# A change to a kernel

A Trainium2 kernel in Tile for eight cores. Each change is traced through the code before it is run; then its result is given, and at the end why.

## The inputs

From the reference program:

~~~python
kernel_name = 'mk_sandwich_d1_jaxref_r8_426251'
~~~

The reference program's inputs, by name, type and shape, before any split over the cores:

~~~text
L0_attn_x: bfloat16 [32, 256, 128]
L0_attn_Wq: bfloat16 [128, 128]
L0_attn_bq: bfloat16 [128]
L0_attn_Wk: bfloat16 [128, 128]
L0_attn_bk: bfloat16 [128]
L0_attn_Wv: bfloat16 [128, 128]
L0_attn_bv: bfloat16 [128]
L0_attn_Wo: bfloat16 [128, 128]
L0_attn_bo: bfloat16 [128]
L0_attn_gamma: bfloat16 [128]
L0_attn_beta: bfloat16 [128]
L0_ffn_gate_w: bfloat16 [8, 128]
L0_ffn_w_gate: bfloat16 [8, 512, 128]
L0_ffn_w_up: bfloat16 [8, 512, 128]
L0_ffn_w_down: bfloat16 [8, 128, 512]
~~~

## The kernel

This version passes the check below.

~~~python
import numpy as np
from concourse import mybir
AF = mybir.ActivationFunctionType
ALU = mybir.AluOpType
f32 = mybir.dt.float32
bf = mybir.dt.bfloat16
X = mybir.AxisListType.X
P = 128
NB = 4
S = 256
D = 128
H = 16
E = 8
EPS = 1e-5
ALL8 = ("core_a", "core_b", "hbm")
RG = [list(range(8))]
def input_shard_spec():
    return {
        "L0_attn_x": (ALL8, None, None),
        "L0_ffn_w_gate": (ALL8, None, None),
        "L0_ffn_w_up": (ALL8, None, None),
        "L0_ffn_w_down": (ALL8, None, None),
    }
def _constants():
    pos = np.arange(S, dtype=np.float32)[:, None]
    div = np.exp(np.arange(0, D, 2, dtype=np.float32) * (-np.log(10000.0) / D)).astype(np.float32)
    pe = np.zeros((S, D), np.float32)
    pe[:, 0::2] = np.sin(pos * div)
    pe[:, 1::2] = np.cos(pos * div)
    pe = pe.reshape(P, 2, D)
    peT = pe.transpose(2, 1, 0).reshape(P, S)
    ident = np.eye(P, dtype=np.float32)
    q = np.arange(P)
    msk = (((q[:, None] % 32) // 8) == np.arange(4)[None, :]).astype(np.float32)
    sgn = np.where(q < 32, 1.0, -1.0).astype(np.float32)[:, None]
    ini = np.where(q < 32, 0.0, 65.0).astype(np.float32)[:, None]
    first = np.concatenate([ident, peT, msk, sgn, ini], axis=1).astype(np.float32)
    iota = np.broadcast_to(np.arange(1, 65, dtype=np.float32)[:, None], (64, E)).reshape(1, 512)
    iota = np.broadcast_to(iota, (P, 512))
    second = np.concatenate([pe.reshape(P, S), iota], axis=1).astype(np.float32)
    return np.ascontiguousarray(first), np.ascontiguousarray(second)
def kernel(tc, ins, outs):
    nc = tc.nc
    V, A, G, T = nc.vector, nc.scalar, nc.gpsimd, nc.tensor
    x_d = ins["L0_attn_x"]
    out_d = outs[0]
    c1, c2 = _constants()
    c1_d = nc.inline_tensor(c1, name="consts1")
    c2_d = nc.inline_tensor(c2, name="consts2")
    from contextlib import ExitStack
    with ExitStack() as es:
        cp = es.enter_context(tc.sbuf_pool(name="cp", bufs=1))
        wp = es.enter_context(tc.sbuf_pool(name="wp", bufs=2))
        psc = es.enter_context(tc.psum_pool(name="psc", bufs=2))
        pbk = es.enter_context(tc.psum_pool(name="pbk", bufs=1))
        halves = []
        for i in range(4):
            bank = pbk.tile([P, 512], f32, name=f"bank{i}")
            halves += [bank[:, 0:256], bank[:, 256:512]]
        turn = {}
        def mmt(ring, dtype=f32):
            i = turn.get(ring, 0)
            turn[ring] = i + 1
            h = halves[ring[i % len(ring)]]
            return h if dtype == f32 else h.bitcast(dtype)
        R_PV = (0, 1)
        R_PU = (2, 3)
        R_PRE = (4, 5)
        R_CH = (4, 5)
        R_RT = (6, 7)
        R_GT = (0, 1, 2, 3)
        R_PY = (6, 7, 4, 5)
        xs = [cp.tile([P, 2, D], bf, name=f"x{b}") for b in range(NB)]
        cst = cp.tile([P, 390], f32, name="cst")
        cst2 = cp.tile([P, 768], f32, name="cst2")
        wqkvo = cp.tile([P, 4, D], bf, name="wqkvo")
        bcg = cp.tile([P, 3, D], bf, name="bcg")
        bcol = cp.tile([P, 4], bf, name="bcol")
        gw = cp.tile([E, D], bf, name="gw")
        wex = cp.tile([P, 3, 512], bf, name="wex")
        def ldx(eng, b):
            eng.dma_start(out=xs[b][:].rearrange("p j d -> p (j d)"),
                          in_=x_d[b, :, :].rearrange("(p j) d -> p (j d)", j=2))
        def ldw(eng, i):
            eng.dma_start(out=wqkvo[:, i, :], in_=ins["L0_attn_" + ("Wq", "Wk", "Wv", "Wo")[i]][:, :])
        def ldb(eng, i):
            with nc.allow_non_contiguous_dma(reason="bias column"):
                eng.dma_start(out=bcol[:, i:i + 1], in_=ins["L0_attn_" + ("bq", "bk", "bv")[i]][:].unsqueeze(1))
        ldx(nc.sync, 0)
        nc.scalar.dma_start(out=cst[:], in_=c1_d[:, :])
        ldw(nc.sync, 0)
        ldw(nc.scalar, 1)
        ldb(nc.sync, 0)
        ldb(nc.scalar, 1)
        ldw(nc.sync, 2)
        ldx(nc.sync, 1)
        ldx(nc.sync, 2)
        ldx(nc.sync, 3)
        ldb(nc.sync, 2)
        ldw(nc.sync, 3)
        nc.sync.dma_start(out=cst2[:], in_=c2_d[:, :])
        for i, n in enumerate(("gamma", "beta", "bo")):
            nc.sync.dma_start(out=bcg[:, i, :], in_=ins["L0_attn_" + n][:].partition_broadcast(P))
        nc.sync.dma_start(out=wex[:, 0, :], in_=ins["L0_ffn_w_gate"][0].rearrange("(p i) d -> p (i d)", i=4))
        nc.sync.dma_start(out=wex[:, 1, :], in_=ins["L0_ffn_w_up"][0].rearrange("(p i) d -> p (i d)", i=4))
        nc.sync.dma_start(out=wex[:, 2, :], in_=ins["L0_ffn_w_down"][0])
        nc.sync.dma_start(out=gw[:], in_=ins["L0_ffn_gate_w"][:, :])
        idf = cst[:, 0:128]
        peT = cst[:, 128:384]
        kmsk = cst[:, 384:388]
        sgn = cst[:, 388:389]
        ini = cst[:, 389:390]
        pe = cst2[:, 0:256].rearrange("p (j d) -> p j d", j=2)
        epst = cp.tile([P, 1], f32, name="epst")
        V.memset(epst[:], EPS)
        mhalf = cp.tile([P, 8], f32, name="mhalf")
        G.memset(mhalf[:], -0.5)
        ones = cp.tile([64, P], f32, name="ones")
        G.memset(ones[:], 1.0)
        bcol32 = cp.tile([P, 2], f32, name="bcol32")
        wo32 = cp.tile([P, D], f32, name="wo32")
        gb = cp.tile([P, 2, D], f32, name="gb")
        idb = cp.tile([P, P], bf, name="idb")
        iota = cp.tile([P, 64, E], bf, name="iota")
        pe2 = cp.tile([P, 2, D], f32, name="pe2")
        bvb = cp.tile([P, P], bf, name="bvb")
        bo2 = cp.tile([P, D], f32, name="bo2")
        gwT = cp.tile([P, E], f32, name="gwT")
        def consts_a():
            G.tensor_copy(bcol32[:, 0:1], bcol[:, 0:1])
            G.tensor_copy(bcol32[:, 1:2], bcol[:, 1:2])
        def consts_b():
            yield 0
            G.tensor_copy(idb[:], idf)
            G.tensor_copy(bvb[:], bcol[:, 2:3].to_broadcast([P, P]))
            pbo = mmt(R_PRE)
            T.matmul(pbo[:, 0:D], bvb[:], wqkvo[:, 3, :], start=True, stop=True)
            V.tensor_tensor(bo2[:], pbo[:, 0:D], bcg[:, 2, :], op=ALU.add)
            G.tensor_tensor(pe2[:], pe, bo2[:].unsqueeze(1).to_broadcast([P, 2, D]), op=ALU.add)
        def consts_c():
            yield 0
            G.tensor_copy(wo32[:], wqkvo[:, 3, :])
            G.tensor_copy(gb[:], bcg[:, 0:2, :])
            G.tensor_copy(iota[:].rearrange("p j e -> p (j e)"), cst2[:, 256:768])
            pgw = mmt(R_PRE, bf)
            T.transpose(pgw[:, 0:E], gw[:], idb[0:E, 0:E])
            V.tensor_copy(gwT[:], pgw[:, 0:E])
        def rstd_of(mv, n, name, act):
            r = wp.tile([P, n], f32, name=name)
            if act:
                A.activation(r[:], mv[:, :, 1], AF.Ln, bias=epst[:])
                A.activation(r[:], r[:], AF.Exp, scale=-0.5)
            else:
                G.tensor_scalar(r[:], mv[:, :, 1], EPS, None, op0=ALU.add)
                G.tensor_tensor(r[:], r[:], mhalf[:, 0:n], op=ALU.pow)
            return r
        def stats(src, name, act=False):
            n = len(src)
            st = wp.tile([P, n, 6], f32, name=name + "st")
            mv = wp.tile([P, n, 2], f32, name=name + "mv")
            for i, s in enumerate(src):
                V.bn_stats(st[:, i, :], s)
            for i, s in enumerate(src):
                V.bn_aggr(mv[:, i, :], st[:, i, :])
            return mv, rstd_of(mv, n, name + "r", act)
        def neg_mr(mv, r, n, name):
            nm = wp.tile([P, n], f32, name=name)
            V.scalar_tensor_tensor(nm[:], mv[:, :, 0], -1.0, r[:], op0=ALU.mult, op1=ALU.mult)
            return nm
        hres, pvs = [None] * NB, [None] * NB
        vaug = [None] * NB
        for b in range(NB):
            vaug[b] = cp.tile([P, 2, H, 32], bf, name=f"va{b}")
            V.memset(vaug[b][:], 0.0)
            V.memset(vaug[b][:, :, :, 8:9], 1.0)
        qT = [cp.tile([P, S], bf, name=f"q{b}") for b in range(NB)]
        kT = [cp.tile([P, 4, S], bf, name=f"k{b}") for b in range(NB)]
        xn = [cp.tile([P, 2, D], f32, name=f"xn{b}") for b in range(NB)]
        def ln1():
            mv, r = stats([xs[0][:, j, :] for j in range(2)], "l1a", act=False)
            nm = neg_mr(mv, r, 2, "l1an")
            A.activation(xn[0][:, 0, :], xs[0][:, 0, :], AF.Identity, scale=r[:, 0:1], bias=nm[:, 0:1])
            V.tensor_scalar(xn[0][:, 1, :], xs[0][:, 1, :], mv[:, 1, 0:1], r[:, 1:2], op0=ALU.subtract, op1=ALU.mult)
        def ln1b():
            mv, r = stats([xs[b][:, j, :] for b in range(1, NB) for j in range(2)], "l1b")
            nm = neg_mr(mv, r, 6, "l1bn")
            for b in range(1, NB):
                for j in range(2):
                    i = (b - 1) * 2 + j
                    G.tensor_scalar(xn[b][:, j, :], xs[b][:, j, :], r[:, i:i + 1], nm[:, i:i + 1], op0=ALU.mult, op1=ALU.add)
        def resid(b):
            hr = cp.tile([P, 2, D], f32, name=f"hr{b}")
            G.tensor_tensor(hr[:], xn[b][:], pe2[:], op=ALU.add)
            hres[b] = hr
        def pre(b):
            R_PRE = (4, 5, 6, 7) if b == 0 else (4, 5)
            ph = mmt(R_PRE)
            for j in range(2):
                T.transpose(ph[:, j * P:(j + 1) * P], xn[b][:, j, :], idf)
            hT = wp.tile([P, S], bf, name="hT")
            V.tensor_tensor(hT[:], ph[:, 0:S], peT, op=ALU.add)
            yield 1
            pk = mmt(R_PRE)
            T.matmul(pk[:, 0:S], wqkvo[:, 1, :], hT[:], start=True, stop=True)
            pq = mmt(R_PRE)
            T.matmul(pq[:, 0:S], wqkvo[:, 0, :], hT[:], start=True, stop=True)
            if b == 0:
                A.activation(qT[b][:], pq[:, 0:S], AF.Identity, bias=bcol32[:, 0:1])
                for g in range(4):
                    V.tensor_scalar(kT[b][:, g, :], pk[:, 0:S], bcol32[:, 1:2], kmsk[:, g:g + 1], op0=ALU.add, op1=ALU.mult)
            else:
                kc = wp.tile([P, S], bf, name="kc")
                V.tensor_scalar(kc[:], pk[:, 0:S], bcol32[:, 1:2], None, op0=ALU.add)
                V.tensor_scalar(qT[b][:], pq[:, 0:S], bcol32[:, 0:1], None, op0=ALU.add)
                for g in range(4):
                    V.tensor_scalar(kT[b][:, g, :], kc[:], kmsk[:, g:g + 1], None, op0=ALU.mult)
            yield 1
            pv = mmt(R_PRE)
            for j in range(2):
                T.matmul(pv[:, j * D:(j + 1) * D], hT[:, j * P:(j + 1) * P], wqkvo[:, 2, :], start=True, stop=True)
            V.tensor_copy(vaug[b][:, :, :, 0:8], pv[:, 0:S].rearrange("p (j h e) -> p j h e", j=2, h=H))
        scale = float(1.0 / np.sqrt(8.0))
        def run(gen):
            for _ in gen:
                pass
        def scores(i):
            b, g, rp = i // 8, i // 2 % 4, i % 2
            sc = psc.tile([P, 2, 2, S], f32, name="sc", tag="sc")
            for t in range(2):
                for hh in range(2):
                    r = 32 * (2 * rp + hh)
                    T.matmul(sc[:, hh, t, :], kT[b][r:r + 32, g, t * P:(t + 1) * P],
                             qT[b][r:r + 32, :], start=True, stop=True)
            pt = ptp.tile([P, 2, 2, S], bf, name="pt")
            A.activation(pt[:].rearrange("p a t s -> p (a t s)"), sc[:].rearrange("p a t s -> p (a t s)"),
                         AF.Exp, scale=scale)
            return pt
        pvs = {}
        def values(i, pt):
            b, g, rp = i // 8, i // 2 % 4, i % 2
            if rp == 0:
                pvs[i // 2] = mmt(R_PV)
            pv = pvs[i // 2]
            for t in range(2):
                for hh in range(2):
                    r = 2 * rp + hh
                    T.matmul(pv[32 * r:32 * r + 32, :], vaug[b][:, t, 4 * r + g, :], pt[:, hh, t, :],
                             start=(t == 0), stop=(t == 1), skip_group_check=True)
            if rp == 1:
                oU = wp.tile([P, S], f32, name="oU")
                V.tensor_copy(oU[:], pv[:])
                pvs[i // 2] = oU
        def normalise(k):
            b, g = k // 4, k % 4
            oU = pvs[k]
            pu = mmt(R_PU)
            for j in range(2):
                T.transpose(pu[:, j * P:(j + 1) * P], oU[:, j * P:(j + 1) * P], idf)
            puv = pu[:].rearrange("p (j r c) -> p j r c", j=2, r=4)
            rin = wp.tile([P, 2, 4], f32, name="rin")
            V.reciprocal(rin[:], puv[:, :, :, 8])
            V.tensor_tensor(os_[b][:, :, :, g, :], puv[:, :, :, 0:8], rin[:].unsqueeze(3).to_broadcast([P, 2, 4, 8]), op=ALU.mult)
        os_ = [cp.tile([P, 2, 4, 4, 8], f32, name=f"o{b}") for b in range(NB)]
        ptp = es.enter_context(tc.sbuf_pool(name="ptp", bufs=4))
        r2m, zbs, x1 = [None] * NB, [None] * NB, [None] * NB
        logs = [None] * NB
        def chain(b, lg, bi, act=False):
            po = mmt(R_CH)
            for j in range(2):
                T.transpose(po[:, j * P:(j + 1) * P], os_[b][:, j].rearrange("p r g e -> p (r g e)"), idf)
            oT = wp.tile([P, S], f32, name="oT")
            (A.copy if act else V.tensor_copy)(oT[:], po[:, 0:S])
            yield 1
            py = mmt(R_CH)
            for j in range(2):
                T.matmul(py[:, j * D:(j + 1) * D], oT[:, j * P:(j + 1) * P], wo32[:], start=True, stop=True)
            y = wp.tile([P, 2, D], f32, name="y")
            V.tensor_tensor(y[:].rearrange("p j d -> p (j d)"), py[:, 0:S], hres[b][:].rearrange("p j d -> p (j d)"), op=ALU.add)
            mv, r = stats([y[:, j, :] for j in range(2)], "l2", act)
            w = wp.tile([P, 2, D], f32, name="w")
            for j in range(2):
                V.scalar_tensor_tensor(w[:, j, :], y[:, j, :], mv[:, j, 0:1], gb[:, 0, :], op0=ALU.subtract, op1=ALU.mult)
                V.scalar_tensor_tensor(w[:, j, :], w[:, j, :], r[:, j:j + 1], gb[:, 1, :], op0=ALU.mult, op1=ALU.add)
            mv2, r2 = stats([w[:, j, :] for j in range(2)], "l3", act)
            c = cp.tile([P, 2], f32, name=f"c{b}")
            V.tensor_tensor(c[:], mv2[:, :, 0], r2[:], op=ALU.mult)
            r2m[b] = c
            xx = cp.tile([P, 2, D], f32, name=f"x1{b}")
            for j in range(2):
                V.scalar_tensor_tensor(xx[:, j, :], w[:, j, :], r2[:, j:j + 1], xs[b][:, j, :], op0=ALU.mult, op1=ALU.add)
            x1[b] = xx
            mv3, r3 = stats([xx[:, j, :] for j in range(2)], "l4", act)
            z = wp.tile([P, 2, D], f32, name="z")
            for j in range(2):
                V.tensor_scalar(z[:, j, :], xx[:, j, :], mv3[:, j, 0:1], r3[:, j:j + 1], op0=ALU.subtract, op1=ALU.mult)
            zb = cp.tile([P, 2, D], bf, name=f"zb{b}")
            G.tensor_copy(zb[:], z[:])
            zbs[b] = zb
            yield 8
            pz = mmt(R_CH)
            for j in range(2):
                T.transpose(pz[:, j * P:(j + 1) * P], z[:, j, :], idf)
            zT = wp.tile([P, S], f32, name="zT")
            (A.copy if act else V.tensor_copy)(zT[:], pz[:, 0:S])
            yield 1
            pl = mmt(R_CH)
            for j in range(2):
                T.matmul(pl[:, j * E:(j + 1) * E], zT[:, j * P:(j + 1) * P], gwT[:], start=True, stop=True)
            V.tensor_copy(lg[:, :, bi, :], pl[:, 0:2 * E].rearrange("p (j e) -> p j e", j=2))
        affs = [cp.tile([P, 2, 4, E], f32, name=f"aff{i}") for i in range(2)]
        for t in affs:
            G.memset(t[:], 0.0)
        wall = cp.tile([P, 8, 1536], bf, name="wall")
        def weights():
            wT = cp.tile([P, 1536], bf, name="wT")
            for m in range(3):
                pw = mmt(R_RT, bf)
                for i in range(4):
                    src = wex[:, m, i * 128:(i + 1) * 128] if m < 2 else wex[:, m, :].rearrange("p (q i) -> p i q", i=4)[:, i, :]
                    T.transpose(pw[:, i * P:(i + 1) * P], src, idb[:])
                yield 2
                V.tensor_copy(wT[:, m * 512:(m + 1) * 512], pw[:, 0:512])
            with tc.collective(replica_groups=RG, shared_outs=[wall[:]], sems=1) as cc:
                inc = cc.remote_dma_broadcast_einops(wall[:], wT[:], remote_sem=cc.sems[0], repeat="R p f -> S p R f")
                cc.wait_inc(cc.sems[0], inc, acquire=[wall[:]])
        res = {}
        def router(bs, lg, gi):
            n = len(bs)
            m = wp.tile([P, 2, n], f32, name="rm")
            V.tensor_reduce(m[:], lg[:], axis=X, op=ALU.max)
            e = wp.tile([P, 2, n, E], f32, name="re")
            V.tensor_tensor(e[:], lg[:], m[:].unsqueeze(3).to_broadcast([P, 2, n, E]), op=ALU.subtract)
            A.activation(e[:], e[:], AF.Exp)
            V.tensor_reduce(m[:], e[:], axis=X, op=ALU.add)
            V.reciprocal(m[:], m[:])
            aff = affs[gi]
            V.tensor_tensor(aff[:, :, 0:n, :], e[:], m[:].unsqueeze(3).to_broadcast([P, 2, n, E]), op=ALU.mult)
            affb = wp.tile([P, 2, n, E], bf, name="affb")
            G.tensor_copy(affb[:], aff[:, :, 0:n, :])
            yield 2
            pa = mmt(R_RT)
            T.transpose(pa[0:64, 0:P], aff[:].rearrange("p j b e -> p (j b e)"), idf)
            aT = wp.tile([64, P], f32, name="aT")
            V.tensor_copy(aT[:], pa[0:64, 0:P])
            wk = wp.tile([64, P], f32, name="wk")
            m8 = wp.tile([64, 65], f32, name="m8")
            V.memset(m8[:, 0:1], 3.0e38)
            cur = aT
            for it in range(8):
                V.max(m8[:, 1 + 8 * it:9 + 8 * it], cur[:])
                if it < 7:
                    V.match_replace(wk[:], m8[:, 1 + 8 * it:9 + 8 * it], cur[:], -1e30)
                    cur = wk
            mb = wp.tile([32, 65], f32, name="mb")
            V.tensor_copy(mb[:], m8[32:64, ::-1])
            V.tensor_tensor(mb[:], m8[0:32, :], mb[:], op=ALU.min)
            thr = wp.tile([64, 1], f32, name="thr")
            V.tensor_reduce(thr[0:32, :], mb[:], axis=X, op=ALU.max)
            V.tensor_copy(thr[32:64, :], thr[0:32, :])
            msk = wp.tile([64, P], f32, name="msk")
            V.tensor_scalar(msk[:], aT[:], thr[:], sgn[0:64], op0=ALU.is_ge, op1=ALU.mult)
            cum = wp.tile([64, P], f32, name="cum")
            V.tensor_tensor_scan(cum[:], ones[:], msk[:], ini[0:64], op0=ALU.mult, op1=ALU.add)
            posT = wp.tile([64, P], f32, name="posT")
            V.scalar_tensor_tensor(posT[:], aT[:], thr[:], cum[:], op0=ALU.is_ge, op1=ALU.mult)
            yield 9
            pp = mmt(R_RT)
            T.transpose(pp[:, 0:64], posT[:], idf[0:64, 0:64])
            pos = wp.tile([P, 2, 4, E], bf, name="pos")
            V.tensor_copy(pos[:].rearrange("p j b e -> p (j b e)"), pp[:, 0:64])
            xin = cp.tile([P, E, n, 64], bf, name=f"xin{gi}")
            GT = cp.tile([P, 2, E, P], bf, name=f"GT{gi}")
            ohs = {}
            for bi, b in enumerate(bs):
                for j in range(2):
                    oh = ohp.tile([P, 64, E], bf, name="oh")
                    V.tensor_tensor(oh[:], iota[:], pos[:, j, bi, :].unsqueeze(1).to_broadcast([P, 64, E]), op=ALU.is_equal)
                    ohs[b, j] = oh
                for hf in range(2):
                    px = mmt(R_RT)
                    for j in range(2):
                        T.matmul(px[:], zbs[b][:, j, :], ohs[b, j][:, 32 * hf:32 * hf + 32, :].rearrange("p j e -> p (j e)"),
                                 start=(j == 0), stop=(j == 1))
                    (A.copy if hf else V.tensor_copy)(xin[:, :, bi, 32 * hf:32 * hf + 32], px[:].rearrange("p (k e) -> p e k", e=E))
            gs = cp.tile([P, E], f32, name=f"gs{gi}")
            def late():
                pg = mmt(R_GT)
                for bi, b in enumerate(bs):
                    for ee in range(E):
                        for j in range(2):
                            T.matmul(pg[64 * bi:64 * bi + 64, ee:ee + 1], ohs[b, j][:, :, ee], affb[:, j, bi, ee:ee + 1],
                                     start=(j == 0), stop=(j == 1))
                V.tensor_copy(gs[:], pg[:, 0:E])
                for j in range(2):
                    for hf in range(2):
                        pT = mmt(R_GT, bf)
                        for bi, b in enumerate(bs):
                            for e4 in range(4):
                                T.transpose(pT[64 * bi:64 * bi + 64, e4 * P:(e4 + 1) * P], ohs[b, j][:, :, 4 * hf + e4], idb[:])
                        A.copy(GT[:, j, 4 * hf:4 * hf + 4].rearrange("p e s -> p (e s)"), pT[:])
            res[gi] = (xin, GT, gs, late)
        ohp = es.enter_context(tc.sbuf_pool(name="ohp", bufs=8))
        def ffn(bs, xin, GT, gs, late, gi):
            n = len(bs)
            W = n * 64
            ysb = cp.tile([P, E, D], bf, name=f"ysb{gi}")
            py = None
            for ee in range(E):
                if ee == 1:
                    late()
                gu = psc.tile([P, 2, 4, W], f32, name="gu", tag="sc")
                for m in range(2):
                    for i in range(4):
                        T.matmul(gu[:, m, i, :], wall[:, ee, m * 512 + i * 128:m * 512 + (i + 1) * 128],
                                 xin[:, ee].rearrange("p b k -> p (b k)"), start=True, stop=True)
                sg = wp.tile([P, 4, W], bf, name="sg")
                A.activation(sg[:], gu[:, 0], AF.Silu)
                hh = wp.tile([P, 4, W], bf, name="hh")
                V.tensor_tensor(hh[:], sg[:], gu[:, 1], op=ALU.mult)
                if ee % 2 == 0:
                    py = mmt(R_PY)
                for i in range(4):
                    T.matmul(py[0:W, (ee % 2) * D:(ee % 2 + 1) * D], hh[:, i, :], wall[:, ee, 1024 + i * 128:1024 + (i + 1) * 128],
                             start=(i == 0), stop=(i == 3))
                if ee % 2 == 1:
                    V.tensor_tensor(ysb[:, ee - 1:ee + 1, :], py[:].rearrange("p (e d) -> p e d", e=2),
                                    gs[:, ee - 1:ee + 1].unsqueeze(2).to_broadcast([P, 2, D]), op=ALU.mult)
            for bi, b in enumerate(bs):
                pf = mmt(R_PY)
                for j in range(2):
                    for ee in range(E):
                        T.matmul(pf[:, j * D:(j + 1) * D], GT[64 * bi:64 * bi + 64, j, ee, :],
                                 ysb[64 * bi:64 * bi + 64, ee, :], start=(ee == 0), stop=(ee == E - 1))
                mv, r = stats([pf[:, j * D:(j + 1) * D] for j in range(2)], "l5")
                nm = wp.tile([P, 2], f32, name="l5n")
                V.scalar_tensor_tensor(nm[:], mv[:, :, 0], -1.0, r[:], op0=ALU.mult, op1=ALU.mult)
                V.tensor_tensor(nm[:], nm[:], r2m[b][:], op=ALU.subtract)
                vv = wp.tile([P, 2, D], f32, name="vv")
                ob = wp.tile([P, 2, D], bf, name="ob")
                for j in range(2):
                    A.activation(vv[:, j, :], pf[:, j * D:(j + 1) * D], AF.Identity, scale=r[:, j:j + 1], bias=nm[:, j:j + 1])
                V.tensor_tensor(ob[:], vv[:], x1[b][:], op=ALU.add)
                send(b, ob)
        def send(b, ob):
            ev = cp.tile([P, 8, 2 * D], bf, name=f"ev{b}")
            with tc.collective(replica_groups=RG, shared_outs=[ev[:]], sems=1) as cc:
                inc = cc.remote_dma_broadcast_einops(ev[:], ob[:].rearrange("p j d -> p (j d)"), remote_sem=cc.sems[0], repeat="R p f -> S p R f")
                cc.wait_inc(cc.sems[0], inc, acquire=[ev[:]])
            nc.sync.dma_start(out=out_d.rearrange("(r b) (p j) d -> b p r (j d)", b=NB, j=2)[b], in_=ev[:])
        lgA = cp.tile([P, 2, 2, E], f32, name="lgA")
        lgB = cp.tile([P, 2, 2, E], f32, name="lgB")
        dum = wp.tile([P, 1], f32, name="dum")
        A.activation(dum[:], epst[:], AF.Exp)
        consts_a()
        ln1()
        def seq(*gens):
            for g in gens:
                yield from g
        def wait_for(n, g):
            yield n
            yield from g
        tracks = []
        def track(start, *gens):
            tracks.append([start, seq(*gens)])
        def tick(step):
            for tr in tracks:
                if tr[1] is not None and tr[0] <= step:
                    try:
                        tr[0] = step + max(1, next(tr[1]))
                    except StopIteration:
                        tr[1] = None
        def resid_g(b):
            resid(b)
            yield 1
        def finish():
            for tr in tracks:
                if tr[1] is not None:
                    run(tr[1])
        track(2, pre(1))
        track(5, consts_b(), resid_g(0), resid_g(1), resid_g(2), resid_g(3), consts_c())
        track(8, pre(2))
        track(13, pre(3))
        track(10, chain(0, lgA, 0))
        track(12, weights())
        track(18, chain(1, lgA, 1))
        track(29, router([0, 1], lgA, 0))
        track(26, chain(2, lgB, 0))
        ENG = mybir.EngineType
        with tc.manual_schedule(engines={ENG.PE, ENG.Activation}):
            run(pre(0))
            ln1b()
            pts = {0: scores(0)}
            for i in range(33):
                if i + 1 < 32:
                    pts[i + 1] = scores(i + 1)
                if i >= 1:
                    values(i - 1, pts.pop(i - 1))
                if i >= 3 and i % 2 == 1:
                    normalise((i - 3) // 2)
                tick(i)
            normalise(15)
        finish()
        run(chain(3, lgB, 1))
        run(router([2, 3], lgB, 1))
        ffn([0, 1], *res[0], 0)
        ffn([2, 3], *res[1], 1)
~~~

## The check

Each version is built for the chip and then run in the instruction-level simulator with its race detector on. The run must end, and the outputs must be finite and agree with the reference within bounds. A version can fail by a data race, a semaphore race, a deadlock, NaN or inf, wrong values, a read of memory that it has not written, or a refusal by the build. The simulator fills memory that was never written with NaN and refuses most reads of bytes that still belong to an earlier tile. Tile gives a tile its slot at its first write; tiles of one tag take their slots in the order in which the code first writes them, while other ready work may be reordered; a deadlock over slots is found when the kernel is built. The race detector takes semaphore waits and drains, with what follows from them, as order. Queue order serves between TensorE's matmuls and transposes, except in the row-tile case below; on another engine it does not order a compute instruction's write after an earlier compute instruction's read, whatever the distance. It also counts as data races, when nothing orders them, two engines on one PSUM bank and 32-partition quadrant, reads included; two matmuls from different row tiles of one tiling mode into one bank and quadrant; and two Pool instructions in which different Q7 cores both read or both write the same 16 partitions, the cores being counted from each operand's start partition. A wait on an engine's compute instruction covers its earlier compute instructions. Most reads of SBUF or PSUM bytes last written under another tensor's name are refused, padding included.

## Change 1, to the kernel above

~~~diff
--- before.py
+++ after.py
@@ -53,9 +53,10 @@
         wp = es.enter_context(tc.sbuf_pool(name="wp", bufs=2))
         psc = es.enter_context(tc.psum_pool(name="psc", bufs=2))
         pbk = es.enter_context(tc.psum_pool(name="pbk", bufs=1))
-        halves = []
+        halves, halves_full = [], []
         for i in range(4):
             bank = pbk.tile([P, 512], f32, name=f"bank{i}")
+            halves_full.append(bank[:])
             halves += [bank[:, 0:256], bank[:, 256:512]]
         turn = {}
         def mmt(ring, dtype=f32):
@@ -66,7 +67,7 @@
         R_PV = (0, 1)
         R_PU = (2, 3)
         R_PRE = (4, 5)
-        R_CH = (4, 5)
+        R_CH = (6, 7)
         R_RT = (6, 7)
         R_GT = (0, 1, 2, 3)
         R_PY = (6, 7, 4, 5)
@@ -199,7 +200,7 @@
                 T.transpose(ph[:, j * P:(j + 1) * P], xn[b][:, j, :], idf)
             hT = wp.tile([P, S], bf, name="hT")
             V.tensor_tensor(hT[:], ph[:, 0:S], peT, op=ALU.add)
-            yield 1
+            yield 2
             pk = mmt(R_PRE)
             T.matmul(pk[:, 0:S], wqkvo[:, 1, :], hT[:], start=True, stop=True)
             pq = mmt(R_PRE)
@@ -214,7 +215,7 @@
                 V.tensor_scalar(qT[b][:], pq[:, 0:S], bcol32[:, 0:1], None, op0=ALU.add)
                 for g in range(4):
                     V.tensor_scalar(kT[b][:, g, :], kc[:], kmsk[:, g:g + 1], None, op0=ALU.mult)
-            yield 1
+            yield 2
             pv = mmt(R_PRE)
             for j in range(2):
                 T.matmul(pv[:, j * D:(j + 1) * D], hT[:, j * P:(j + 1) * P], wqkvo[:, 2, :], start=True, stop=True)
@@ -270,7 +271,7 @@
                 T.transpose(po[:, j * P:(j + 1) * P], os_[b][:, j].rearrange("p r g e -> p (r g e)"), idf)
             oT = wp.tile([P, S], f32, name="oT")
             (A.copy if act else V.tensor_copy)(oT[:], po[:, 0:S])
-            yield 1
+            yield 2
             py = mmt(R_CH)
             for j in range(2):
                 T.matmul(py[:, j * D:(j + 1) * D], oT[:, j * P:(j + 1) * P], wo32[:], start=True, stop=True)
@@ -302,7 +303,7 @@
                 T.transpose(pz[:, j * P:(j + 1) * P], z[:, j, :], idf)
             zT = wp.tile([P, S], f32, name="zT")
             (A.copy if act else V.tensor_copy)(zT[:], pz[:, 0:S])
-            yield 1
+            yield 2
             pl = mmt(R_CH)
             for j in range(2):
                 T.matmul(pl[:, j * E:(j + 1) * E], zT[:, j * P:(j + 1) * P], gwT[:], start=True, stop=True)
@@ -314,7 +315,7 @@
         def weights():
             wT = cp.tile([P, 1536], bf, name="wT")
             for m in range(3):
-                pw = mmt(R_RT, bf)
+                pw = mmt(R_PRE, bf)
                 for i in range(4):
                     src = wex[:, m, i * 128:(i + 1) * 128] if m < 2 else wex[:, m, :].rearrange("p (q i) -> p i q", i=4)[:, i, :]
                     T.transpose(pw[:, i * P:(i + 1) * P], src, idb[:])
@@ -449,6 +450,8 @@
             nc.sync.dma_start(out=out_d.rearrange("(r b) (p j) d -> b p r (j d)", b=NB, j=2)[b], in_=ev[:])
         lgA = cp.tile([P, 2, 2, E], f32, name="lgA")
         lgB = cp.tile([P, 2, 2, E], f32, name="lgB")
+        warm = cp.tile([P, 512], bf, name="warm")
+        G.memset(warm[:], 0.25)
         dum = wp.tile([P, 1], f32, name="dum")
         A.activation(dum[:], epst[:], AF.Exp)
         consts_a()
@@ -476,17 +479,20 @@
             for tr in tracks:
                 if tr[1] is not None:
                     run(tr[1])
-        track(2, pre(1))
-        track(5, consts_b(), resid_g(0), resid_g(1), resid_g(2), resid_g(3), consts_c())
+        track(1, pre(1))
+        track(6, consts_b(), resid_g(0), resid_g(1), resid_g(2), resid_g(3), consts_c())
         track(8, pre(2))
-        track(13, pre(3))
+        track(15, pre(3))
         track(10, chain(0, lgA, 0))
-        track(12, weights())
+        track(20, weights())
         track(18, chain(1, lgA, 1))
         track(29, router([0, 1], lgA, 0))
         track(26, chain(2, lgB, 0))
+        pbk_w = [halves_full[0], halves_full[1]]
         ENG = mybir.EngineType
         with tc.manual_schedule(engines={ENG.PE, ENG.Activation}):
+            for i in range(13):
+                T.matmul(pbk_w[i % 2], warm[:, 0:P], warm[:], start=True, stop=True)
             run(pre(0))
             ln1b()
             pts = {0: scores(0)}
~~~

### Trace

1. The diff, in order:
- `halves_full.append(bank[:])`: keeps a [128, 512] fp32 view of each of the four `pbk` banks.
- `R_CH = (6, 7)`: the chain's products move from bank2 to bank3. The tuple now equals `R_RT`, so the two share one `turn` counter.
- Two `yield 1` become `yield 2` in `pre`.
- Two `yield 1` become `yield 2` in `chain`, before `py` and before `pl`.
- `weights`: `pw = mmt(R_PRE, bf)`, so halves 4 and 5 instead of 6 and 7.
- New SBUF tile `warm`, [128, 512] bf16, with a Pool memset.
- Track starts: `pre(1)` 2→1, constants 5→6, `pre(3)` 13→15, `weights` 12→20. `chain(0)` 10, `chain(1)` 18, `chain(2)` 26 and `router` 29 stay.
- 13 warm-up matmuls into `halves_full[0]` and `halves_full[1]` at the head of the manual schedule.

2. Warm-up matmuls. Is each operand legal and written? `T.matmul(pbk_w[i % 2], warm[:, 0:P], warm[:], start=True, stop=True)` takes K=128, a stationary operand of 128 columns and a moving operand of 512 columns, and writes 512 fp32, which is 2048 bytes: exactly one PSUM bank, the limit the Trainium skill gives for one matmul. `G.memset(warm[:], 0.25)` stands before the block under the same name and covers all 512 columns. The results in bank0 and bank1 are never read. The next users of those banks, `values` with `start=(t == 0)` and the transposes of `normalise`, come from TensorE too, in issue order, and overwrite. The operands use all row groups, so no row-tile conflict arises. Closed. `warm` adds 1 KiB per partition.

3. `weights` in bank2. `pw` is written, then `yield 2`, and only then does `V.tensor_copy(wT[:, ...], pw[:, 0:512])` read it. Does another user of `R_PRE` take the same half in between? Runs: step 20 transposes m=0; step 22 copies m=0 and transposes m=1; step 24 copies m=1 and transposes m=2; step 26 copies m=2 and sends. Other takers of (4, 5): `pre(1)` at 1, 3, 5; `consts_b`; `pre(2)` at 8, 10, 12; `consts_c`; `pre(3)` at 15, 17, 19. The last ends at 19, before 20. `chain` no longer takes these halves. Closed by the start of 20.

4. The constants track. `tick` sets `tr[0] = step + max(1, next(tr[1]))`, so a `yield 0` costs one step. Step 6: `consts_b` yields 0. Step 7: its body, then `resid(0)`. Steps 8, 9, 10: `resid(1)`, `resid(2)`, `resid(3)`. Step 11: `consts_c` yields 0. Step 12: its body writes `wo32`, `gb`, `iota`, `gwT`. Does `chain(0)` read `wo32` earlier? It starts at 10 with `po`, and now resumes at 12 for `py`. At step 12 the constants track stands before it in `tracks`, so `G.tensor_copy(wo32[:], ...)` is traced first. `idb` is written at 7 and `weights` reads it at 20. Closed, with no step to spare.

5. `pre` against the scores. `pre(1)`: `kT[1]` and `qT[1]` at step 3, `vaug[1]` at step 5; `scores(8)` is traced at i=7 and `values(8)` at i=9. `pre(2)`: 10 and 12, against i=15 and i=17. `pre(3)`: 17 and 19, against i=23 and i=25. The `hT` lifetimes 1–5, 8–12 and 15–19 do not overlap, so two slots suffice. Closed.

6. `chain` starts against `normalise`. `normalise((i - 3) // 2)` finishes k=3 at i=9, k=7 at i=17, k=11 at i=25, so `os_[0]`, `os_[1]`, `os_[2]` are whole before 10, 18, 26. `po`, `py`, `pz` and `pl` are each read before the next yield, so sharing halves 6 and 7 with the router loses no product. Closed.

7. Does `chain` write its logits before the router reads them? `chain(0)`: 10, 12, 20, 22, so `lgA[:, :, 0, :]` is written at 22. `chain(1)`: `po` at 18; `yield 2` gives 20 for `py` and the norms; `yield 8` gives 28 for `pz` and `zT`; `yield 2` gives 30 for `pl` and `V.tensor_copy(lg[:, :, bi, :], ...)` with bi=1. With the old delays these steps were 18, 19, 27, 28, one before the router.

8. `track(29, router([0, 1], lgA, 0))` still starts at 29. The generator has no yield before `V.tensor_reduce(m[:], lg[:], axis=X, op=ALU.max)`, so that reduction over all of [128, 2, 2, 8] is traced at tick 29. At tick 29 the `chain(1)` track holds 30 and is skipped. `lgA` comes from `cp.tile` with no memset, and its only writers are the two chains. The 16 columns of bi=1 on every partition are therefore unwritten when the reduction reads them.

9. Could scheduling put the write first after all? The dependencies are recorded in trace order: the copy at tick 30 is a write after the read at 29, so it is held behind the reduction. The next reader, `V.tensor_tensor(e[:], lg[:], ...)`, also runs at tick 29 before the router's first yield. No order delivers the second logits to these two reads. No fault of ordering arises, as the write is made to follow the read.

10. What the read meets: `lgA` has its slot from chain(0)'s write at 22, and half of it holds never-written bytes, filled with NaN. The refusal is at that read; if it were let through, NaN would spread into `m`, `e` and the affinities.

11. Weighing: the warm-up, bank moves and constants close. The read at step 29 of logits written at step 30 is certain on every schedule. The forecast is a read of unwritten memory, with NaN in the router as the nearest alternative face of the same fault.

Verdict before the run: it reads memory that it has not written, or goes out of bounds (chance of passing: 3 in 100).

### Result

The version read memory that it had not written, or went out of bounds.

~~~text
concourse.bass_interp.WorkerFailure: Worker process crashed during simulation: 1 (exit code 1), 2 (exit code 1), 3 (exit code 1), 4 (exit code 1), 5 (exit code 1), 6 (exit code 1), 7 (exit code 1), 8 (exit code 1)
Worker 1 raised RuntimeError: Attempt to read data for sbuf tensor lgA_195 (id: 52) accessed memory that's partially uninitialized
(The other workers' errors are in this exception's `raised`, and on stderr.)
~~~

## Trying a fix

Steps 7 and 8 found this fault: the message's `lgA_195` is the tile `lgA`, partially uninitialized because the bi=1 logits come at tick 30, after the router's `V.tensor_reduce` at 29. The start of `track(29, router([0, 1], lgA, 0))` must follow the longer chain delays.

~~~diff
--- before.py
+++ after.py
@@ -487,5 +487,5 @@
         track(20, weights())
         track(18, chain(1, lgA, 1))
-        track(29, router([0, 1], lgA, 0))
+        track(30, router([0, 1], lgA, 0))
         track(26, chain(2, lgB, 0))
         pbk_w = [halves_full[0], halves_full[1]]
~~~

At tick 30 the `chain(1)` track stands before the router in `tracks`, so its logits copy is traced first and the reduction waits for it. The router then resumes at 32, the last tick, and its remainder runs in `finish()` as before. There is no step to spare, but the order within a tick is fixed. No tile is added. The remaining risk is a fault in the moved banks or the warm-up that the early stop hid; their uses close on recount. Chance of passing: 91 in 100.

The patched version passed the check.

The run confirms that the moved start closes the refused read, and no second fault shows in the simulator; the patched version was not run on a chip. The patch cures the fault: the second logits are now written before the reduction reads them. It gives up one tick of the router's early start, with its second part at 32 instead of 31. Taking the second `yield 2` of `chain`, the one before `pl`, back to `yield 1` would by the code also serve (not run), at the cost of part of the change: the logits copy of `chain(1)` would then stand at tick 29, traced before the router. The first `yield 2` has to stay, since without it `chain(0)` would read `wo32` at tick 11, before the constants track writes it at tick 12.

## Why change 1 failed

The deciding rule is that Tile records the dependencies on a tile in the order in which its accesses are traced, so a write traced after a read is held behind that read. The order comes from the code: the table of track starts, the delays inside the generators and, within one tick, the place in `tracks`.

Before the change the last part of `chain(1)` ran at tick 28, so the router's start protected the same lines by one tick.

A chip would be harmed as well: the code has it take the maximum and the softmax of batch 1 over stale SBUF bytes (not run).

The trace in hindsight. The cause is the one that the trace named, and steps 7 and 8 decided it. The result settles the alternative left in step 11: the read itself is refused, as step 10 has it, before any NaN spreads.

The patched version keeps the warm-up matmuls, the moves of `R_CH` and `weights` and the constants with no step to spare, so the closures in steps 2, 3, 4 and 6 stand in the simulator. The trace named no second fault, and the run of the patched version shows none.

To carry over. When the delays inside a generator on a hand-set step table change, recompute the ticks of its writes and reads and compare each read with the write that it needs; at equal ticks the place in `tracks` decides. A reader traced before the write does not see it, and meets unwritten memory where nothing wrote those bytes earlier.
